# A change to a kernel

A Trainium2 kernel in raw Bass. Each change is traced through the code before it is run; then its result is given, and at the end why.

## The inputs

The reference program's inputs, by name, type and shape:

~~~text
x: float32 [3125, 64]
src: int32 [103125]
dst: int32 [103125]
edge_attr_3: float32 [103125, 3]
L0_gnn_W: float32 [64, 64]
L0_gnn_c: float32 [1]
L1_gnn_W: float32 [64]
L1_gnn_a: float32 [128]
L2_gnn_Wd1: float32 [3, 64]
L2_gnn_bd1: float32 [64]
L2_gnn_g1: float32 [64]
L2_gnn_b1: float32 [64]
L2_gnn_Wd2: float32 [64, 64]
L2_gnn_bd2: float32 [64]
L2_gnn_g2: float32 [64]
L2_gnn_b2: float32 [64]
L2_gnn_W1: float32 [64, 64]
L2_gnn_W2: float32 [64, 64]
L2_gnn_W3: float32 [64, 64]
L3_gnn_W1_l: float32 [64, 128]
L3_gnn_W1_r: float32 [64, 128]
L3_gnn_b1: float32 [128]
L3_gnn_W3_l: float32 [128, 64]
L3_gnn_W3_r: float32 [128, 64]
L3_gnn_b3: float32 [64]
~~~

## The kernel

This version passes the check below. Parts that the changes do not touch are left out, as marked.

~~~python
from contextlib import ExitStack
import concourse.bass as bass
import numpy as np
from concourse import mybir
P = 128
N = 3125
E = 103125
F = 64
NBK = -(-N // P)
NP = NBK * P
PADN = NP - 1
CT = 4
NCH = -(-E // (2 * CT * P))
NT = 2 * CT * NCH
# ... lines 15 to 22 stand in the diff
BIG = 1e30
ALU = mybir.AluOpType
ACT = mybir.ActivationFunctionType
AX = mybir.AxisListType
F32 = mybir.dt.float32
F16 = mybir.dt.float16
BF16 = mybir.dt.bfloat16
I32 = mybir.dt.int32
def tools(nc, ctx):
    used = []
# ... lines 33 to 36 left out
    def sb(name, shape, dt=F32):
        return ctx.enter_context(nc.sbuf_tensor(name, shape, dt))
    def ps(name, shape):
        return ctx.enter_context(nc.psum_tensor(name, shape, F32))
    def sem(name, pool_dma=False):
        if pool_dma:
            return nc.alloc_semaphore(name)
        used.append(ctx.enter_context(nc.semaphore(name)))
        return used[-1]
    return sb, ps, sem
def network_weights(nc, d, k, sb, sem):
# ... lines 48 to 53 left out
    wl, step, placed = sem("en_wl"), sem("en_step"), sem("en_placed")
# ... lines 55 to 64 left out
    def centre(dve, centred):
        then = Count(dve, step)
        V, TS = nc.vector, nc.vector.tensor_scalar
# ... lines 68 to 77 left out
        V.memset(mean1[:, :], 0.0).then_inc(centred, 1)
    def place(sp):
        sp.wait_ge(step, steps["centred"])
        for h in range(2):
            sp.dma_start(blk1[4 * h:4 * h + 4, h * F:(h + 1) * F], wd1[:, :]).then_inc(placed, 16)
            sp.dma_start(blk2[h * F:(h + 1) * F, h * F:(h + 1) * F], wd2[:, :]).then_inc(placed, 16)
            sp.dma_start(pc[h * F:(h + 1) * F, 4:5], bd2[:, :]).then_inc(placed, 16)
        sp.wait_ge(placed, 16 * 6)
    return load, centre, place, {"wd1": wd1}
WIN = 16
NW = NP // WIN
# ... lines 89 to 94 stand in the diff
        raw = sb("raw_ends", [P, 2, NG, P], I32)
        rawf = sb("raw_ends_f", [P, 2, NG, P], F32)
        cur = sb("dst_cur", [P, NT], I32)
        prev = sb("dst_prev", [P, NT], I32)
# ... lines 99 to 112 stand in the diff
        prod = sb("wd1_prod", [F, 10])
        gram = sb("wd1_gram", [P, 10])
        tps = ctx.enter_context(nc.psum_tensor("tps", [P, 2, 4, BANK], F32))
# ... lines 116 to 118 left out
        ready_f = sem("ends_float")
        turned = sem("ends_turned")
# ... lines 121 to 128 stand in the diff
        prods = sem("wd1_prods")
        gram_ready = sem("gram_ready")
# ... lines 131 to 136 left out
        load_weights, centre_weights, place_weights, w = network_weights(nc, d, k, sb, sem)
        full = NT // P
        rest = NT - full * P
        def spans(i):
            return tps[:, i, 2:4, :].rearrange("p a b -> p (a b)")[:, 0:NT]
        with nc.Block() as block:
            @block.tensor
            def _(pe):
                pe.wait_ge(ready_f, 2)
                for i in (1, 0):
                    for g in range(NG):
                        n = P if g < full else rest
                        last = nc.tensor.transpose(tps[:, i, g // 4, (g % 4) * P:(g % 4) * P + n],
                                                   rawf[0:n, i, g, :], k["ident"][0:n, 0:n])
                    last.then_inc(turned, 1)
                pe.wait_ge(sel_ready, 3)
                for i in range(2):
                    for h in range(2):
                        a, b = h * BANK, min(NT, (h + 1) * BANK)
# ... lines 156 to 171 stand in the diff
                act.wait_ge(formed, 1)
                nc.scalar.activation(form[:, 0, :], form[:, 0, :], ACT.Ln, bias=k["eps"][:, 0:1]).then_inc(lned, 1)
# ... lines 174 to 176 left out
            def _(dve):
                V, TT, TS, STT = (nc.vector, nc.vector.tensor_tensor, nc.vector.tensor_scalar,
                                  nc.vector.scalar_tensor_tensor)
                then = Count(dve, step)
                then(V.tensor_copy(ends[:, 0, :], k["ident"][:, 0:1].to_broadcast([P, P])))
                then(V.tensor_copy(ends[:, 1, :], k["ident"][:, P - 1:P].to_broadcast([P, P])))
                V.memset(cnt[:, :], 0.0).then_inc(sel_ready, 1)
                dve.wait_ge(loaded, 64)
                for i in range(2):
                    V.tensor_copy(rawf[:, i, 0:full, :], raw[:, i, 0:full, :])
                    V.tensor_copy(rawf[0:rest, i, full, :], raw[0:rest, i, full, :]).then_inc(ready_f, 1)
# ... lines 188 to 190 left out
                for h in range(2):
                    a, b = h * BANK, min(NT, (h + 1) * BANK)
                    V.tensor_copy(dst_col[:, a:b], tps[:, 1, h, 0:b - a]).then_inc(sel_ready, 1)
                dve.wait_ge(sel_ready, 3)
                dve.wait_ge(turned, 2)
# ... lines 196 to 202 stand in the diff
                        thr = k["win_first"][:, 2 * i + half:2 * i + half + 1]
# ... lines 204 to 216 stand in the diff
                for i in range(4):
                    TS(prod[:, o:o + 1], wt[:, i:i + 1], wt[:, i:i + 1], 1 / F, ALU.mult, ALU.mult)
# ... lines 219 to 225 stand in the diff
                then(V.tensor_copy(gram[:, :], tps[:, 1, 1, 0:10]))
                def g(i, j):
# ... lines 228 to 230 left out
                for i in range(3):
                    then(TS(form[:, i, :], attr[:, i, :], g(i, i), g(i, 3), ALU.mult, ALU.add))
                    for j in range(i + 1, 3):
                        then(STT(out=form[:, i, :], in0=attr[:, j, :], scalar=g(i, j), in1=form[:, i, :],
                                 op0=ALU.mult, op1=ALU.add))
                    then(TT(form[:, i, :], form[:, i, :], attr[:, i, :], ALU.mult))
                then(TT(form[:, 1, :], form[:, 1, :], form[:, 2, :], ALU.add))
# ... lines 238 to 259 stand in the diff
            @block.sync
            def _(sp):
                for i, t in enumerate((d["src"], d["dst"])):
                    v = t[1:EP + 1] if i else t[0:EP]
                    sp.dma_start(raw[:, i, 0:full, :],
                                 v[0:full * P * P].rearrange("(g p e) -> p g e", p=P, e=P)).then_inc(loaded, 16)
                    sp.dma_start(raw[0:rest, i, full, :],
                                 v[full * P * P:EP].rearrange("(p e) -> p e", e=P)).then_inc(loaded, 16)
# ... lines 268 to 287 left out
def constants(nc, k):
    with ExitStack() as ctx:
        _, _, sem = tools(nc, ctx)
# ... lines 291 to 297 stand in the diff
            def _(pool):
# ... lines 299 to 305 stand in the diff
                    G.memset(k[name][:, :], v).then_inc(made, 1)
                G.memset(k["ones16"][:, :], 1.0).then_inc(made, 1)
                pool.wait_ge(made, 7)
                def where(name, op, fill, base, pattern, mult):
                    return G.affine_select(out=k[name][:, :], in_=k[name][:, :], compare_op=op, fill=fill, base=base,
                                           pattern=pattern, channel_multiplier=mult)
                where("ident", ALU.not_equal, 1.0, 0, [[-1, P]], 1)
                where("upper", ALU.is_ge, 0.0, 0, [[1, P]], -1)
                where("is_pad", ALU.is_ge, 1.0, N - 1, [[-P, NBK]], -1)
                where("half_sel", ALU.is_ge, 0.0, 0, [[1, P]], -F).then_inc(made, 1)
                pool.wait_ge(made, 8)
# ... lines 317 to 326 stand in the diff
LN_EPS = 1e-5
M_MIN = 1e-16
SELF_NEAR = float(np.arcsinh(np.sqrt(M_MIN)))
# ... lines 330 to 333 left out
class Count:
    def __init__(self, eng, sem):
        self.eng, self.sem, self.n, self.at = eng, sem, 0, {}
    def __call__(self, ins, name=None):
        self.mark(ins, name)
        self.eng.wait_ge(self.sem, self.n)
# ... lines 340 to 353 left out
        last = nc.tensor.transpose(psum[0:width, b // 4, (b % 4) * P:(b % 4 + 1) * P], nodes[:, b, 0:width],
                                   k["ident"][:, :])
# ... lines 356 to 358 left out
        last = nc.tensor.transpose(psum[:, b // 7, (b % 7) * width:(b % 7 + 1) * width],
                                   cols[0:width, b * P:(b + 1) * P], k["ident"][0:width, 0:width])
    last.then_inc(last_sem, 1)
def norm_sq(nc, then, out, v, sq, name=None):
    then(nc.vector.tensor_tensor(sq[:, :, :], v, v, ALU.mult))
    then(nc.vector.tensor_reduce(out, sq[:, :, :], AX.X, ALU.add), name)
def limit_norm(nc, then, v, nrm, t, lim, c2=None):
# ... lines 366 to 379 left out
    then(nc.vector.scalar_tensor_tensor(out=out, in0=out, scalar=0.5, in1=small, op0=ALU.mult, op1=ALU.subtract))
# ... lines 381 to 392 left out
        sb, ps, sem = tools(nc, ctx)
# ... lines 394 to 554 left out
        sb, ps, sem = tools(nc, ctx)
        m = sb("pd_m", [P, 2, NP])
        root1 = sb("pd_root1", [P, 2, NP])
        cnt = sb("pd_cnt", [P, 2, NP])
        out = sb("pd_out", [P, 2, NP])
        top = sb("pd_top", [P, NP])
# ... lines 561 to 569 left out
        root, added, logs, masked_, lowered = (
            [sem(f"pd_{x}{c}") for c in range(2)] for x in ("root", "added", "logs", "masked", "lowered"))
        lhs_ready, loaded, stored, fixed = (
            [sem(f"pd_{x}{s}") for s in range(2)] for x in ("lhs_ready", "loaded", "stored", "fixed"))
        prods, used = sem("pd_prods"), sem("pd_used")
        top_zero, top_turned, top_taken, diag, row, row_out = (
            sem(f"pd_{x}") for x in ("top_zero", "top_turned", "top_taken", "diag", "row", "row_out"))
# ... lines 577 to 637 left out
                    nc.tensor.matmul(dn[:, b % 2, 0:P], k["ones"][:, :], dg[:, b % 2, :],
                                     start=True, stop=True).then_inc(row, 1)
# ... lines 640 to 701 left out
                nc.vector.tensor_scalar(off[:, :], k["ident"][:, :], -1.0, 1.0, ALU.mult, ALU.add).then_inc(not_diag, 1)
                nc.vector.tensor_scalar(self_near[:, :], k["ident"][:, :], SELF_NEAR - HALF_OFF, None,
                                        ALU.mult).then_inc(not_diag, 1)
# ... lines 705 to 732 left out
                    nc.vector.tensor_scalar(dg[:, b % 2, :], k["ident"][:, :], topc[:, b:b + 1], None,
                                            ALU.mult).then_inc(diag, 1)
def zero_sums(nc, k, acc, rows):
    for i, (a, w) in enumerate(SPANS):
        last = nc.tensor.matmul(acc[0:rows, i, 0:w], k["zeros"][:, 0:rows], k["zeros"][:, 0:w],
                                start=True, stop=False, skip_group_check=True)
# ... lines 739 to 741 left out
        sb, ps, sem = tools(nc, ctx)
        near = sb("ns_near", [P, 2, NP])
        cnt = sb("ns_cnt", [P, 2, NP])
# ... lines 745 to 747 left out
        acc = ps("ns_acc", [P, 7, BANK])
        near_loaded, cnt_loaded, zed, exped, val_ready, summed = (
            [sem(f"ns_{x}{s}") for s in range(2)]
            for x in ("near_loaded", "cnt_loaded", "zed", "exped", "val_ready", "summed"))
        weighed = [[sem(f"ns_weighed{s}_{c}") for c in range(2)] for s in range(2)]
        done = sem("ns_done")
# ... lines 754 to 828 left out
        sb, ps, sem = tools(nc, ctx)
# ... lines 830 to 889 left out
        sb, ps, sem = tools(nc, ctx)
# ... lines 891 to 895 left out
        copied, loaded, compared, reduced, summed, kept = (
            sem(f"te_{x}") for x in ("copied", "loaded", "compared", "reduced", "summed", "kept"))
# ... lines 898 to 921 left out
                nc.tensor.matmul(fp[:, 0:1], fall[:, :], k["ones"][:, 0:1], start=True, stop=True).then_inc(summed, 1)
def sort_edges(nc, d, k):
    with ExitStack() as ctx:
        sb, ps, sem = tools(nc, ctx)
# ... lines 926 to 929 left out
        hot = sb("so_hot", [P, NP], F16)
        base = sb("so_base", [P, NP])
        tmp = sb("so_tmp", [P, NP])
        place = sb("so_place", [P, NT])
        half = sb("so_half", [P, NT])
        aplace = sb("so_aplace", [P, NT])
        before = sb("so_before", [P, P], F16)
        rest = sb("so_rest", [P, P], F16)
# ... lines 938 to 941 left out
        acc = ps("so_acc", [P, 7, BANK])
        loaded, made, masks_ready, step, shifted = (
            sem(f"so_{x}") for x in ("loaded", "made", "masks_ready", "step", "shifted"))
        hots, used, ranked, counted, put, based = (
            sem(f"so_{x}") for x in ("hots", "used", "ranked", "counted", "put", "based"))
# ... lines 947 to 949 left out
        with nc.Block() as block:
            @block.sync
            def _(sp):
                falls = sp.value_load(k["unsorted"][0:1, 0:1], min_val=0, max_val=EP)
                with sp.If(falls > 0):
                    with nc.allow_non_contiguous_dma(reason="edge columns, on this path alone"):
# ... lines 956 to 958 left out
                        for h in range(2):
                            for j in range(3):
                                row = d["attr_given"][4 * h + j].rearrange("(t p) -> p t", p=P)
                                sp.dma_start(attr[:, j, h * HT:(h + 1) * HT], row).then_inc(loaded, 16)
            @block.tensor
            def _(pe):
                falls = pe.value_load(k["unsorted"][0:1, 0:1], min_val=0, max_val=EP)
                with pe.If(falls > 0):
                    def add(w, start):
                        for i, (a, n) in enumerate(SPANS):
                            last = nc.tensor.matmul(acc[:, i, 0:n], w, hot[:, a:a + n], start=start, stop=False,
                                                    skip_group_check=True)
# ... lines 971 to 977 left out
                    nc.tensor.matmul(acc[0:1, 6, BANK - 1:BANK], all_[:, 0:1], all_[:, 0:1], start=False, stop=True,
                                     skip_group_check=True).then_inc(counted, 1)
# ... lines 980 to 987 left out
            def _(pool):
                falls = pool.value_load(k["unsorted"][0:1, 0:1], min_val=0, max_val=EP)
                with pool.If(falls > 0):
                    G = nc.gpsimd
# ... lines 992 to 995 left out
                    G.affine_select(out=before[:, :], in_=before[:, :], compare_op=ALU.is_gt, fill=0.0, base=0,
                                    pattern=[[1, P]], channel_multiplier=-1)
                    G.affine_select(out=rest[:, :], in_=rest[:, :], compare_op=ALU.is_ge, fill=0.0, base=0,
                                    pattern=[[-1, P]], channel_multiplier=1).then_inc(masks_ready, 1)
# ... lines 1000 to 1009 left out
            def _(dve):
                falls = dve.value_load(k["unsorted"][0:1, 0:1], min_val=0, max_val=EP)
                with dve.If(falls > 0):
                    V, TT, TS = nc.vector, nc.vector.tensor_tensor, nc.vector.tensor_scalar
# ... lines 1014 to 1025 left out
                    first = then.n
                    with dve.Fori(0, NT) as t:
# ... lines 1028 to 1030 left out
                        TT(tmp[:, :], base[:, :], accv, ALU.add).then_inc(put, 1)
                        dve.wait_ge(put, t + 1)
                        TT(tmp[:, :], tmp[:, :], hot[:, :], ALU.mult).then_inc(step, 1)
                        dve.wait_ge(step, 2 * t + first + 1)
                        V.tensor_reduce(place[:, bass.ds(t, 1)], tmp[:, :], AX.X, ALU.add).then_inc(step, 1)
                        dve.wait_ge(step, 2 * t + first + 2)
# ... lines 1037 to 1039 left out
                    first = then.n
                    with dve.Fori(0, NT) as t:
                        dve.wait_ge(sent, 80 * t)
                        one = bass.ds(t, 1)
                        V.tensor_copy(vali[:, 0:1], srcs[:, one])
                        V.tensor_copy(vali[:, 1:2], dsts[:, one])
                        for j in range(3):
                            V.tensor_copy(val[:, 2 + j:3 + j], attr[:, j, one])
                            TS(pl[:, 2 + j:3 + j], aplace[:, one], float(j * (EP // 2)), None, ALU.add)
                        V.tensor_copy(pl[:, 0:1], place[:, one])
                        TS(pl[:, 1:2], place[:, one], 1.0, None, ALU.add).then_inc(shifted, 1)
# ... lines 1051 to 1150 stand in the diff
                for s in range(2):
                    sp.wait_ge(stored[s], 16 * (NGRP // 2))
            @block.gpsimd
            def _(pool):
                G = nc.gpsimd
                G.memset(sel[:, :, :], 1.0).then_inc(sel_made, 1)
                pool.wait_ge(sel_made, 1)
                G.affine_select(out=sel[:, :, :], in_=sel[:, :, :], compare_op=ALU.is_ge, fill=0.0, base=0,
                                pattern=[[P, NPW], [-NPW, P]], channel_multiplier=1).then_inc(sel_made, 1)
                pool.wait_ge(sel_made, 2)
                G.affine_select(out=sel[:, :, :], in_=sel[:, :, :], compare_op=ALU.is_ge, fill=0.0, base=NPW - 1,
# ... lines 1162 to 1168 stand in the diff
    act.wait_ge(dsem, at_["var"])
    nc.scalar.sqrt(nr, var).then_inc(asem, 1)
def attention_rows(nc, d, k):
    with ExitStack() as ctx:
        sb, ps, sem = tools(nc, ctx)
# ... lines 1174 to 1183 left out
        with nc.Block() as block:
            @block.sync
            def _(sp):
                sp.dma_start(wrow[:, :], d["W1"].unsqueeze(0).to_broadcast([P, F])).then_inc(loaded, 16)
                sp.dma_start(a2row[:, :], d["a1"][F:2 * F].unsqueeze(0).to_broadcast([P, F])).then_inc(loaded, 16)
                sp.dma_start(a1[:, :], d["a1"][0:F].unsqueeze(1)).then_inc(loaded, 16)
# ... lines 1190 to 1219 left out
def score_sums(nc, d, k):
    with ExitStack() as ctx:
        sb, ps, sem = tools(nc, ctx)
        cnt = sb("ss_cnt", [P, 2, NP])
# ... lines 1224 to 1226 left out
        acc = ps("ss_acc", [P, 7, BANK])
        loaded, relued, added, exped, val_ready, summed = (
# ... lines 1229 to 1232 left out
        done = sem("ss_done")
# ... lines 1234 to 1305 left out
        sb, ps, sem = tools(nc, ctx)
# ... lines 1307 to 1336 left out
                    then(nc.vector.tensor_tensor(den[:, lo:hi], rows[:, :, F], k["is_pad"][:, lo:hi], ALU.add))
# ... lines 1338 to 1387 left out
        sb, ps, sem = tools(nc, ctx)
# ... lines 1389 to 1423 left out
        passed = sem("es_sp_passed")
# ... lines 1425 to 1488 left out
                        last = nc.tensor.transpose(w2p[:, t * P:(t + 1) * P], got[:, s, t, 0:4 * F:2], k["ident"][:, :])
# ... lines 1490 to 1492 left out
                        last = nc.tensor.transpose(w3p[:, t * P:(t + 1) * P], got[:, s, t, 1:4 * F:2], k["ident"][:, :])
# ... lines 1494 to 1663 left out
def end_edges(nc, d, k):
    with ExitStack() as ctx:
        sb, ps, sem = tools(nc, ctx)
        col = sb("ee_col", [P, 10, NBK])
        cum, last_, first, stra, has, idf, t1, t2, nr, tot = (col[:, i, :] for i in range(10))
# ... lines 1669 to 1682 left out
        both = sb("ee_both", [P, 2, F])
        pp = ps("ee_pp", [P, 4, BANK])
        dsem, asem, loaded, prods, iotad, summed, spread_tops = (
            sem(f"ee_{x}") for x in ("dve", "act", "loaded", "prods", "iotad", "summed", "spread_tops"))
# ... lines 1687 to 1691 left out
        with nc.Block() as block:
# ... lines 1693 to 1697 left out
            def _(dve):
                then = Count(dve, dsem)
                steps["dve"] = then.at
                V, TT, TS = nc.vector, nc.vector.tensor_tensor, nc.vector.tensor_scalar
# ... lines 1702 to 1759 left out
                nc.tensor.matmul(pp[:, 0, 0:NBK], k["upper"][:, :], deg[:, :], start=True, stop=True)
                nc.tensor.matmul(pp[:, 1, 0:NBK], k["ones"][:, :], deg[:, :], start=True, stop=True).then_inc(prods, 1)
                pe.wait_ge(dsem, at_["there"])
                nc.tensor.matmul(pp[:, 2, 0:1], k["ones"][:, :], there[:, :], start=True, stop=True).then_inc(summed, 1)
                pe.wait_ge(dsem, at_["diag"])
                nc.tensor.matmul(pp[:, 3, 0:2 * F], k["ones"][:, :], diag[:, :, :].rearrange("p a f -> p (a f)"),
                                 start=True, stop=True).then_inc(spread_tops, 1)
# ... lines 1767 to 1787 left out
FIVE = 5
# ... lines 1789 to 1803 left out
def sum_neighbours(nc, d, k, tag, val, agg):
    with ExitStack() as ctx:
        sb, ps, sem = tools(nc, ctx)
        cnt = sb(f"{tag}_cnt", [P, FIVE, NP])
# ... lines 1808 to 1811 left out
        acc = ps(f"{tag}_acc", [P, FIVE, BANK])
        loaded, turned, copied, summed, taken = (
            [sem(f"{tag}_{x}{s}") for s in range(FIVE)] for x in ("loaded", "turned", "copied", "summed", "taken"))
        rest = agg
# ... lines 1816 to 1823 left out
        with nc.Block() as block:
# ... lines 1825 to 1833 left out
                    def copy(h, s):
                        act.wait_ge(summed[s], h)
                        for i, (a, w) in enumerate(SPANS):
                            act.wait_ge(turned[s], NS * h + i + 1)
                            nc.scalar.copy((ct16 if small else ct)[:, s, a:a + w],
                                           tp[:, i % 3, 0:w]).then_inc(copied[s], 1)
# ... lines 1840 to 1873 left out
            def _(dve):
                V, TT = nc.vector, nc.vector.tensor_tensor
# ... lines 1876 to 1896 left out
def sage_values(nc, d, k):
    with ExitStack() as ctx:
        sb, ps, sem = tools(nc, ctx)
        high = sb("sv_high", [P, NBK])
        most = sb("sv_most", [P, 1])
        row = ps("sv_row", [1, BANK])
        step, turned = sem("sv_step"), sem("sv_turned")
        steps = {}
        with nc.Block() as block:
            @block.vector
            def _(dve):
                then = Count(dve, step)
                steps["dve"] = then.at
                V, TS = nc.vector, nc.vector.tensor_scalar
# ... lines 1911 to 1922 left out
                nc.tensor.matmul(row[0:1, 0:P], most[:, 0:1], k["ident"][:, :],
                                 start=True, stop=True).then_inc(turned, 1)
# ... lines 1925 to 2000 left out
def sage_out(nc, d, k):
    with ExitStack() as ctx:
# ... lines 2003 to 2011 left out
        with nc.Block() as block:
            @block.vector
            def _(dve):
                then = Count(dve, dsem)
                steps["dve"] = then.at
                TT = nc.vector.tensor_tensor
# ... lines 2018 to 2030 left out
            def _(sp):
                sp.dma_start(b3[:, :], d["sb3"].unsqueeze(0).to_broadcast([P, F])).then_inc(loaded, 16)
# ... lines 2033 to 2037 left out
def graph_net_kernel(nc, d):
    for name, shape, dt in (("near", (NP, NP), F32),
                            ("counts_part", (NP * NPW, PART), F32), ("attrs", (8, EP // 2), F32),
                            ("starts", (2, EP // 2), BF16), ("w23", (NP, 2 * F), F32), ("top_plane", (P, EP // 2), F32),
                            ("rows", (EP, ROW), F32), ("src", (EP,), I32), ("dst", (EP + 1,), I32),
                            ("attr8", (8, EP // 2), F32)):
        d[name] = nc.dram_tensor(name, shape, dt, kind="Internal").ap()
    d["counts"] = d["counts_part"].rearrange("(r q) n -> r (q n)", q=NPW)
    k = {}
    with ExitStack() as ctx:
        def keep(stack, *what):
# ... lines 2049 to 2066 stand in the diff
            keep(dense, ("val", [P, NBK, W65], F32), ("toprow", [P, NP], F32), ("sdst", [P, 2, NBK], F32),
                 ("hT", [W66, 2, NP], F32))
# ... lines 2069 to 2116 left out
~~~

## The check

Each version is built for the chip and then run in the instruction-level simulator with its race detector on. The run must end, and the outputs must be finite and agree with the reference within bounds. A version can fail by a data race, a semaphore race, a deadlock, NaN or inf, wrong values, a read of memory that it has not written, or a refusal by the build. The simulator fills memory that was never written with NaN and refuses most reads of bytes that still belong to an earlier tile. The race detector takes semaphore waits and drains, with what follows from them, as order. Queue order serves between TensorE's matmuls and transposes, except in the row-tile case below; on another engine it does not order a compute instruction's write after an earlier compute instruction's read, whatever the distance. It also counts as data races, when nothing orders them, two engines on one PSUM bank and 32-partition quadrant, reads included; two matmuls from different row tiles of one tiling mode into one bank and quadrant; and two Pool instructions in which different Q7 cores both read or both write the same 16 partitions, the cores being counted from each operand's start partition. A wait on an engine's compute instruction covers its earlier compute instructions. Most reads of SBUF or PSUM bytes last written under another tensor's name are refused, padding included.

## Change 1, to the kernel above

~~~diff
--- before.py
+++ after.py
@@ -15,8 +15,6 @@
 HT = NT // 2
 EP = NT * P
 NG = -(-NT // P)
-NPAIR = NT // 2
-BITS = (NPAIR + 1).bit_length()
 BANK = 512
 SPANS = [(k * BANK, min(BANK, NP - k * BANK)) for k in range(-(-NP // BANK))]
 SHIFT = NP // 2
@@ -89,6 +87,10 @@
 PART = NP // (P // WIN)
 WPART = NW // 2
 NPW = P // WIN
+BATCH = 8
+NBATCH = -(-(NT + NW - 1) // BATCH)
+NITEM = NBATCH * BATCH
+HI = NITEM // 2
 def edge_tables(nc, d, k):
     with ExitStack() as ctx:
         sb, ps, sem = tools(nc, ctx)
@@ -99,14 +101,27 @@
         starts = sb("start_flags", [P, NT], BF16)
         src_col = sb("src_col", [P, NT])
         dst_col = sb("dst_col", [P, NT])
-        parti = sb("src_part", [P, NT], I32)
         below = sb("below", [P, NT], F32)
         ends = sb("end_rows", [P, 2, P])
         cnt = sb("cnt", [P, 4], F32)
-        cnti = sb("cnti", [P, 4], I32)
-        rng = sb("win_range", [P, 4], F32)
-        row = sb("win_row", [1, 4, NW])
-        rowi = sb("win_row_i", [1, NW], I32)
+        rng = sb("win_range", [P, 8], F32)
+        drops = sb("win_drops", [P, 2], F32)
+        dropi = sb("win_drop_i", [P, 2], I32)
+        here = sb("item_in_win", [P, 2, NITEM])
+        less = sb("item_below", [P, NITEM])
+        wnum = sb("win_number", [P, 2, 2, P])
+        win1 = sb("item_win", [P, NITEM])
+        tile = sb("item_tile", [P, NITEM])
+        pick = sb("item_pick", [P, 2, NITEM])
+        srci = sb("item_src", [P, NITEM])
+        dsti = sb("item_dst", [P, NITEM])
+        parti = sb("item_part", [P, NITEM], I32)
+        octal = sb("octal", [1, BATCH])
+        last_w = sb("item_last", [1, NITEM])
+        banki = sb("item_bank_i", [1, NITEM], I32)
+        bankf = sb("item_bank", [1, NBATCH, BATCH])
+        word = sb("batch_word", [1, NBATCH])
+        top = sb("batch_top", [1, NBATCH], I32)
         attr = sb("attr_planes", [P, 4, NT])
         form = sb("attr_form", [P, 4, NT])
         wt = sb("wd1_t", [F, 4])
@@ -121,8 +136,9 @@
         flags = sem("starts_ready")
         sel_ready = sem("end_rows_ready")
         spread_ = sem("ends_spread")
-        ranged = sem("ranges_ready")
-        rows_ready = sem("range_rows_ready")
+        ranged, started, spotted, based, placed, picked, unpicked, taken, listed, rows_ready = (
+            sem(x) for x in ("ranges_ready", "win_started", "win_spotted", "items_based", "items_placed", "items_picked",
+                             "picks_used", "items_taken", "items_listed", "drop_rows_ready"))
         planes = sem("attr_loaded")
         centred = sem("wd1_centred")
         w_turned = sem("wd1_turned")
@@ -156,16 +172,34 @@
                         last = nc.tensor.matmul(tps[:, i, 2 + h, 0:b - a], ends[:, i, :], dst_col[:, a:b],
                                                 start=True, stop=True)
                 last.then_inc(spread_, 1)
+                pe.wait_ge(ranged, 1)
+                nc.tensor.matmul(tps[:, 0, 0, 0:2], k["upper"][0:WPART, :], rng[0:WPART, 2:4], start=True, stop=True)
+                nc.tensor.matmul(tps[:, 0, 0, 2:3], k["ones"][0:WPART, :], rng[0:WPART, 2:3], start=True,
+                                 stop=True).then_inc(started, 1)
+                pe.wait_ge(spotted, 1)
+                for j in range(2):
+                    for q in range(2):
+                        for half in range(2):
+                            last = nc.tensor.matmul(tps[:, j, 2 + q, 0:HI], wnum[0:WPART, j, half, :],
+                                                    here[0:WPART, half, q * HI:(q + 1) * HI], start=half == 0, stop=half == 1)
+                last.then_inc(based, 1)
+                for half in range(2):
+                    last = nc.tensor.matmul(tps[0:1, 0, 1, half * WPART:(half + 1) * WPART], drops[0:WPART, half:half + 1],
+                                            k["ident"][0:WPART, 0:WPART], start=True, stop=True)
+                last.then_inc(rows_ready, 1)
+                for g in range(NG):
+                    n = P if g < full else rest
+                    pe.wait_ge(picked, g + 1)
+                    for i in range(2):
+                        for q in range(2):
+                            last = nc.tensor.matmul(tps[:, i, 2 + q, 0:HI], rawf[0:n, i, g, :],
+                                                    pick[0:n, g % 2, q * HI:(q + 1) * HI], start=g == 0, stop=g == NG - 1)
+                    last.then_inc(unpicked, 1)
                 pe.wait_ge(centred, 1)
                 nc.tensor.transpose(tps[0:F, 1, 0, 0:4], w["wd1"][0:4, :], k["ident"][0:4, 0:4]).then_inc(w_turned, 1)
                 pe.wait_ge(prods, 1)
                 nc.tensor.matmul(tps[:, 1, 1, 0:10], k["ones"][0:F, :], prod[:, :], start=True,
                                  stop=True).then_inc(gram_ready, 1)
-                pe.wait_ge(ranged, 1)
-                for j in range(4):
-                    last = nc.tensor.matmul(tps[0:1, 0, 0, j * WPART:(j + 1) * WPART], rng[0:WPART, j:j + 1],
-                                            k["ident"][0:WPART, 0:WPART], start=True, stop=True)
-                last.then_inc(rows_ready, 1)
             @block.scalar
             def _(act):
                 nc.scalar.preload_act_table_set("natural_log_exp_and_others")
@@ -196,7 +230,6 @@
                 for h in range(2):
                     a, b = h * BANK, min(NT, (h + 1) * BANK)
                     then(V.tensor_copy(src_col[:, a:b], tps[:, 0, h, 0:b - a]))
-                centre_weights(dve, centred)
                 dve.wait_ge(spread_, 1)
                 for i, end in enumerate((1, 0)):
                     for half in range(2):
@@ -204,13 +237,64 @@
                         j = 2 * i + half
                         then(TS(below[:, :], spans(end), thr, None, ALU.is_lt))
                         then(V.tensor_reduce(cnt[:, j:j + 1], below[:, :], AX.X, ALU.add))
-                then(TS(cnt[:, 2:4], cnt[:, 2:4], 1.0, None, ALU.add))
-                then(V.tensor_copy(cnti[:, :], cnt[:, :]))
-                then(TS(cnti[:, :], cnti[:, :], 1, None, ALU.arith_shift_right))
-                then(V.tensor_copy(rng[:, :], cnti[:, :]))
-                then(TS(rng[:, 0:2], rng[:, 0:2], float(NPAIR - 1), None, ALU.min))
-                then(TT(rng[:, 2:4], rng[:, 2:4], rng[:, 0:2], ALU.subtract))
-                TS(rng[:, 2:4], rng[:, 2:4], 1.0, None, ALU.max).then_inc(ranged, 1)
+                then(TS(rng[:, 0:2], cnt[:, 0:2], float(NT - 1), None, ALU.min))
+                then(TT(rng[:, 2:4], cnt[:, 2:4], rng[:, 0:2], ALU.subtract))
+                then(TS(rng[:, 2:4], rng[:, 2:4], 1.0, None, ALU.max))
+                V.memset(octal[:, 0:1], 1.0).then_inc(ranged, 1)
+                dve.wait_ge(started, 1)
+                then(V.tensor_copy(rng[:, 6:8], tps[:, 0, 0, 0:2]))
+                then(TT(rng[:, 7:8], rng[:, 7:8], tps[:, 0, 0, 2:3], ALU.add))
+                then(TT(rng[:, 4:6], rng[:, 6:8], rng[:, 2:4], ALU.subtract))
+                for half in range(2):
+                    then(TS(less[:, :], k["iota_item"][:, :], rng[:, 6 + half:7 + half], None, ALU.is_lt))
+                    then(STT(out=here[:, half, :], in0=k["iota_item"][:, :], scalar=rng[:, 4 + half:5 + half],
+                             in1=less[:, :], op0=ALU.is_ge, op1=ALU.mult))
+                then(TS(drops[:, :], rng[:, 6:8], float(BATCH - 1), None, ALU.add))
+                then(V.tensor_copy(dropi[:, :], drops[:, :]))
+                then(TS(dropi[:, :], dropi[:, :], 3, None, ALU.arith_shift_right))
+                then(V.tensor_copy(drops[:, :], dropi[:, :]))
+                then(TT(rng[:, 0:2], rng[:, 0:2], rng[:, 4:6], ALU.subtract))
+                for half in range(2):
+                    then(V.tensor_copy(wnum[:, 0, half, :], rng[:, half:half + 1].to_broadcast([P, P])))
+                    then(TS(wnum[:, 1, half, :], k["win_first"][:, 2 + half:3 + half].to_broadcast([P, P]), 1 / WIN, None,
+                            ALU.mult))
+                V.memset(octal[:, 1:2], float(8)).then_inc(spotted, 1)
+                dve.wait_ge(based, 1)
+                both = [tps[:, j, 2:4, 0:HI] for j in range(2)]
+                halves = lambda t: t.rearrange("p (a b) -> p a b", b=HI)
+                then(V.tensor_copy(halves(win1[:, :]), both[1]))
+                then(TT(halves(tile[:, :]), halves(k["iota_item"][:, :]), both[0], ALU.add))
+                for g in range(NG):
+                    if g >= 2:
+                        dve.wait_ge(unpicked, g - 1)
+                    TS(pick[:, g % 2, :], tile[:, :], k["tile_no"][:, g:g + 1], None, ALU.is_equal).then_inc(picked, 1)
+                then(TS(last_w[:, :], win1[0:1, :], 0.0, None, ALU.is_equal))
+                then(STT(out=last_w[:, :], in0=last_w[:, :], scalar=float(NW), in1=win1[0:1, :], op0=ALU.mult, op1=ALU.add))
+                then(TS(last_w[:, :], last_w[:, :], -1.0, None, ALU.add))
+                then(V.tensor_copy(banki[:, :], last_w[:, :]))
+                then(TS(top[:, :], banki[:, BATCH - 1:NITEM:BATCH], 3, None, ALU.arith_shift_right))
+                then(TS(top[:, :], top[:, :], 3 * BATCH, None, ALU.logical_shift_left))
+                then(TS(banki[:, :], banki[:, :], BATCH - 1, None, ALU.bitwise_and))
+                for i in range(2, BATCH):
+                    then(V.memset(octal[:, i:i + 1], float(8**i)))
+                then(V.tensor_copy(bankf[:, :, :].rearrange("p a b -> p (a b)"), banki[:, :]))
+                then(TT(bankf[:, :, :], bankf[:, :, :], octal[:, :].unsqueeze(1).to_broadcast([1, NBATCH, BATCH]), ALU.mult))
+                then(V.tensor_reduce(word[:, :], bankf[:, :, :], AX.X, ALU.add))
+                then(V.tensor_copy(k["batches"][:, :], word[:, :]))
+                then(TT(k["batches"][:, :], k["batches"][:, :], top[:, :], ALU.bitwise_or))
+                dve.wait_ge(rows_ready, 1)
+                then(V.tensor_copy(k["drops"][:, :], tps[0:1, 0, 1, 0:NW]))
+                dve.wait_ge(unpicked, NG)
+                then(V.tensor_copy(halves(srci[:, :]), both[0]))
+                then(V.tensor_copy(halves(dsti[:, :]), both[1]))
+                then(TS(parti[:, :], srci[:, :], 5243.0, None, ALU.mult))
+                then(TS(parti[:, :], parti[:, :], 21, None, ALU.arith_shift_right))
+                then(STT(out=less[:, :], in0=win1[:, :], scalar=-float(WIN), in1=dsti[:, :], op0=ALU.mult, op1=ALU.add))
+                then(TS(less[:, :], less[:, :], float(WIN), float(NPW), ALU.add, ALU.mult))
+                then(TT(k["row_key"][:, :], less[:, :], parti[:, :], ALU.add))
+                then(TS(tile[:, :], parti[:, :], -float(PART), -float(SHIFT), ALU.mult, ALU.add))
+                then(TT(k["col_key"][:, :], tile[:, :], srci[:, :], ALU.add))
+                centre_weights(dve, centred)
                 dve.wait_ge(w_turned, 1)
                 then(V.tensor_copy(wt[:, :], tps[0:F, 1, 0, 0:4]))
                 o = 0
@@ -219,7 +303,6 @@
                     if i < 3:
                         TS(prod[:, o + 1:o + 4 - i], wt[:, i + 1:4], wt[:, i:i + 1], 2 / F, ALU.mult, ALU.mult)
                     o += 4 - i
-                then(V.memset(row[:, 3, :], 0.0))
                 V.memset(k["src_idx"][:, NT:NT + 2 * CT], 0).then_inc(prods, 1)
                 then(V.tensor_copy(k["src_idx"][:, 0:NT], src_col[:, :]))
                 dve.wait_ge(gram_ready, 1)
@@ -238,22 +321,6 @@
                 then(STT(out=form[:, 0, :], in0=form[:, 0, :], scalar=g(3, 3), in1=form[:, 1, :],
                          op0=ALU.add, op1=ALU.add))
                 TS(form[:, 0, :], form[:, 0, :], 0.0, None, ALU.max).then_inc(formed, 1)
-                dve.wait_ge(rows_ready, 1)
-                then(V.tensor_copy(row[:, 0:2, :].rearrange("p a b -> p (a b)"), tps[0:1, 0, 0, 0:2 * NW]))
-                then(V.tensor_tensor_scan(row[:, 2, :], row[:, 1, :], row[:, 3, :], 0.0, ALU.add, ALU.add))
-                then(TT(row[:, 2, :], row[:, 2, :], row[:, 1, :], ALU.subtract))
-                then(TT(row[:, 2, :], row[:, 2, :], row[:, 0, :], ALU.subtract))
-                then(V.tensor_copy(k["pairs"][:, :], row[:, 0, :]))
-                for j, shift in ((1, BITS), (2, 2 * BITS)):
-                    then(V.tensor_copy(rowi[:, :], row[:, j, :]))
-                    then(TS(rowi[:, :], rowi[:, :], shift, None, ALU.logical_shift_left))
-                    then(TT(k["pairs"][:, :], k["pairs"][:, :], rowi[:, :], ALU.bitwise_or))
-                then(TS(parti[:, :], src_col[:, :], 5243.0, None, ALU.mult))
-                then(TS(parti[:, :], parti[:, :], 21, None, ALU.arith_shift_right))
-                then(STT(out=k["row_key"][:, :], in0=dst_col[:, :], scalar=float(NPW), in1=parti[:, :],
-                         op0=ALU.mult, op1=ALU.add))
-                then(TS(below[:, :], parti[:, :], -float(PART), -float(SHIFT), ALU.mult, ALU.add))
-                then(TT(k["col_key"][:, :], below[:, :], src_col[:, :], ALU.add))
                 dve.wait_ge(rooted, 1)
                 for i in range(3):
                     TT(attr[:, i, :], attr[:, i, :], form[:, 3, :], ALU.mult).then_inc(scaled, 1)
@@ -291,7 +358,8 @@
         made, io_made = sem("consts_made"), sem("iota_made")
         ioi = ctx.enter_context(nc.sbuf_tensor("iota_i", [P, NP], I32))
         iop = ctx.enter_context(nc.sbuf_tensor("iota_p", [P, P], I32))
-        iob = ctx.enter_context(nc.sbuf_tensor("iota_b", [P, NW], I32))
+        iob = ctx.enter_context(nc.sbuf_tensor("iota_b", [P, NITEM], I32))
+        iot = ctx.enter_context(nc.sbuf_tensor("iota_t", [P, NG], I32))
         iow = ctx.enter_context(nc.sbuf_tensor("iota_w", [P, 4], I32))
         with nc.Block() as block:
             @block.gpsimd
@@ -299,7 +367,8 @@
                 G = nc.gpsimd
                 G.iota(ioi[:, :], pattern=[[1, NP]], base=-SHIFT, channel_multiplier=0).then_inc(io_made, 1)
                 G.iota(iop[:, :], pattern=[[1, P]], base=0, channel_multiplier=0).then_inc(io_made, 1)
-                G.iota(iob[:, :], pattern=[[P, NW]], base=0, channel_multiplier=0).then_inc(io_made, 1)
+                G.iota(iob[:, :], pattern=[[1, NITEM]], base=0, channel_multiplier=0).then_inc(io_made, 1)
+                G.iota(iot[:, :], pattern=[[P, NG]], base=0, channel_multiplier=1).then_inc(io_made, 1)
                 G.iota(iow[:, :], pattern=[[WIN, 2], [WIN * WPART, 2]], base=0, channel_multiplier=WIN).then_inc(io_made, 1)
                 for name, v in (("ones", 1.0), ("ident", 0.0), ("upper", 1.0), ("is_pad", 0.0), ("half_sel", -BIG),
                                 ("zeros", 0.0)):
@@ -317,10 +386,11 @@
                 where("half_sel", ALU.is_ge, 0.0, F - 1, [[-1, P]], F)
             @block.vector
             def _(dve):
-                dve.wait_ge(io_made, 4)
+                dve.wait_ge(io_made, 5)
                 nc.vector.tensor_copy(k["iota16"][:, :], ioi[:, :])
                 nc.vector.tensor_copy(k["iota_blk"][:, :], iop[:, :])
-                nc.vector.tensor_copy(k["blk_first"][:, :], iob[:, :])
+                nc.vector.tensor_copy(k["iota_item"][:, :], iob[:, :])
+                nc.vector.tensor_copy(k["tile_no"][:, :], iot[:, :])
                 nc.vector.tensor_copy(k["win_first"][:, :], iow[:, :])
 EPS = 1e-15
 CLIP = 0.98
@@ -1051,100 +1121,101 @@
                     dve.wait_ge(sent, 80 * NT)
 GW = 4
 NGRP = NW // GW
-RING = 8
+RING = 3
+assert NBATCH % RING == 0 and NW % (2 * GW) == 0
 ONE = PART
 assert NCH // 2 == NGRP
 def counts(nc, d, k):
     with ExitStack() as ctx:
         sb, ps, sem = tools(nc, ctx)
-        src_hot = sb("src_hot", [P, RING, 2, PART + 2], F16)
-        dst_hot = sb("dst_hot", [P, RING, 2, P], F16)
+        src_hot = sb("src_hot", [P, RING, BATCH, PART + 2], F16)
+        dst_hot = sb("dst_hot", [P, RING, BATCH, P], F16)
         cbuf = sb("cbuf", [P, 2, GW, PART + 2])
         sel = sb("deg_sel", [P, NPW, P])
         degp = sb("deg_part", [P, NW])
         nil = sb("nil_row", [1, BANK], F16)
+        none = sb("nil_bank", [P, PART + 1])
         acc = ps("acc", [P, 2 * GW, BANK])
         nil_made = sem("nil_made")
-        hot, used, summed, sel_made, deg_got, deg_summed = (
-            sem(x) for x in ("hot", "hot_used", "win_summed", "sel_made", "deg_got", "deg_summed"))
+        hot, used, added, sel_made, deg_got, deg_summed, cleared, passed = (
+            sem(x) for x in ("hot", "hot_used", "batch_added", "sel_made", "deg_got", "deg_summed", "bank_cleared",
+                             "win_passed"))
         drained, stored = ([sem(f"{x}{s}") for s in range(2)] for x in ("banks_drained", "counts_stored"))
-        def window(eng, b, i):
-            word = eng.value_load(k["pairs"][0:1, bass.ds(GW * b + i, 1)], min_val=0, max_val=2**31 - 1)
-            first = (word & 2**BITS - 1).with_bounds(min_val=0, max_val=NPAIR - 1)
-            n = (word >> BITS & 2**BITS - 1).with_bounds(min_val=1, max_val=NPAIR)
-            done = (word >> 2 * BITS & 2**(BITS + 2) - 1).with_bounds(min_val=0, max_val=3 * NPAIR)
-            return eng.snap(first), eng.snap((first + n).with_bounds(min_val=1, max_val=NPAIR)), eng.snap(done)
         with nc.Block() as block:
             @block.vector
             def _(dve):
                 V, TS = nc.vector, nc.vector.tensor_scalar
                 V.memset(nil[:, :], 0.0).then_inc(nil_made, 1)
+                V.memset(none[:, :], 0.0).then_inc(nil_made, 1)
                 V.memset(src_hot[:, :, :, PART:PART + 2], 1.0).then_inc(used, RING)
-                def hots(b, i):
-                    p0, p1, done = window(dve, b, i)
-                    with dve.Fori(p0, p1) as t:
-                        slot = dve.snap((done + t) % RING)
-                        dve.wait_ge(used, done + t + 1)
-                        for j in range(2):
-                            TS(dst_hot[:, bass.ds(slot, 1), j, :], k["iota_blk"][:, :].unsqueeze(1),
-                               k["blk_first"][:, bass.ds(GW * b + i, 1)], k["row_key"][:, bass.ds(2 * t + j, 1)],
-                               ALU.add, ALU.is_equal)
-                            last = TS(src_hot[:, bass.ds(slot, 1), j, 0:PART], k["iota16"][:, 0:PART].unsqueeze(1),
-                                      k["col_key"][:, bass.ds(2 * t + j, 1)], None, ALU.is_equal)
-                        last.then_inc(hot, 1)
                 dve.wait_ge(used, RING)
-                with dve.Fori(0, NGRP) as b:
-                    for i in range(GW):
-                        hots(b, i)
+                with dve.Fori(0, NBATCH // RING) as h:
+                    for s in range(RING):
+                        b = RING * h + s
+                        dve.wait_ge(used, b + 1)
+                        for i in range(BATCH):
+                            TS(dst_hot[:, s, i, :].unsqueeze(1), k["iota_blk"][:, :].unsqueeze(1),
+                               k["row_key"][:, bass.ds(BATCH * b + i, 1)], None, ALU.is_equal)
+                            TS(src_hot[:, s, i, 0:PART].unsqueeze(1), k["iota16"][:, 0:PART].unsqueeze(1),
+                               k["col_key"][:, bass.ds(BATCH * b + i, 1)], None, ALU.is_equal).then_inc(hot, 1)
                 dve.wait_ge(deg_summed, 1)
                 V.tensor_copy(k["deg"][:, :], acc[:, 0, 0:NBK])
             @block.tensor
             def _(pe):
-                def adds(b, s, i):
-                    p0, p1, done = window(pe, b, i)
-                    bank = GW * s + i
-                    nc.tensor.matmul(acc[:, bank, 0:PART + 1], nil[:, 0:P], nil[:, 0:PART + 1], start=True, stop=False,
-                                     skip_group_check=True)
-                    with pe.Fori(p0, p1) as t:
-                        slot = pe.snap((done + t) % RING)
-                        pe.wait_ge(hot, done + t + 1)
-                        for j in range(2):
-                            last = nc.tensor.matmul(acc[:, bank, 0:PART + 1], dst_hot[:, bass.ds(slot, 1), j, :],
-                                                    src_hot[:, bass.ds(slot, 1), j, 0:PART + 1],
+                pe.wait_ge(nil_made, 2)
+                for bank in range(2 * GW):
+                    last = nc.tensor.matmul(acc[:, bank, 0:PART + 1], nil[:, 0:P], nil[:, 0:PART + 1], start=True,
+                                            stop=False, skip_group_check=True)
+                last.then_inc(cleared, 2 * GW)
+                pe.wait_ge(cleared, 2 * GW)
+                with pe.Fori(0, NBATCH // RING) as h:
+                    for s in range(RING):
+                        b = RING * h + s
+                        word = pe.value_load(k["batches"][0:1, bass.ds(b, 1)], min_val=0, max_val=2**31 - 1)
+                        banks = [(word >> 3 * i & 7).with_bounds(min_val=0, max_val=7) for i in range(BATCH)]
+                        newest = ((word >> 3 * BATCH << 3) + banks[BATCH - 1]).with_bounds(min_val=0, max_val=NW - 1)
+                        pe.wait_ge(cleared, newest + 1)
+                        for i in range(BATCH):
+                            if i % 4 == 0:
+                                pe.wait_ge(hot, BATCH * b + i + 4)
+                            last = nc.tensor.matmul(acc[:, bass.ds(banks[i], 1), 0:PART + 1], dst_hot[:, s, i, :],
+                                                    src_hot[:, s, i, 0:PART + 1],
                                                     start=False, stop=False, skip_group_check=True)
-                        last.then_inc(used, 1)
-                    nc.tensor.matmul(acc[0:1, bank, BANK - 1:BANK], k["ones16"][:, 0:1], k["ones16"][:, 0:1],
-                                     start=False, stop=True, skip_group_check=True).then_inc(summed, 1)
-                pe.wait_ge(nil_made, 1)
-                with pe.Fori(0, NGRP // 2) as h:
-                    for s in range(2):
-                        pe.wait_ge(drained[s], 2 * h)
-                        for i in range(GW):
-                            adds(2 * h + s, s, i)
+                            if i == BATCH - 1:
+                                last.then_inc(used, 1)
+                        nc.tensor.matmul(acc[0:1, 0, BANK - 1:BANK], nil[:, 0:1], nil[:, 0:1], start=False, stop=False,
+                                         skip_group_check=True).then_inc(added, 1)
                 for s in range(2):
-                    pe.wait_ge(drained[s], NGRP)
+                    pe.wait_ge(drained[s], NW // 2)
                 pe.wait_ge(deg_got, NGRP)
                 pe.wait_ge(sel_made, 3)
+                pe.wait_ge(cleared, NW + 2 * GW)
                 for q in range(NPW):
                     last = nc.tensor.matmul(acc[:, 0, 0:NBK], sel[:, q, :], degp[:, q:NW:NPW],
                                             start=q == 0, stop=q == NPW - 1)
                 last.then_inc(deg_summed, 1)
             @block.scalar
             def _(act):
+                act.wait_ge(nil_made, 2)
                 with act.Fori(0, NGRP // 2) as h:
                     for s in range(2):
+                        g = 2 * h + s
                         act.wait_ge(stored[s], 16 * h)
-                        act.wait_ge(deg_got, 2 * h + s)
-                        for j in range(2):
-                            act.wait_ge(summed, GW * (2 * h + s) + 2 * j + 2)
-                            nc.scalar.copy(cbuf[:, s, 2 * j:2 * j + 2, 0:PART + 1],
-                                           acc[:, GW * s + 2 * j:GW * s + 2 * j + 2, 0:PART + 1])\
-                              .then_inc(drained[s], 1)
+                        act.wait_ge(deg_got, g)
+                        act.sem_inc(passed, 1)
+                        for i in range(GW):
+                            bank = GW * s + i
+                            ready = act.value_load(k["drops"][0:1, bass.ds(GW * g + i, 1)], min_val=1, max_val=NBATCH)
+                            act.wait_ge(added, ready)
+                            act.sem_inc(passed, 1)
+                            nc.scalar.copy(cbuf[:, s, i, 0:PART + 1], acc[:, bank, 0:PART + 1]).then_inc(drained[s], 1)
+                            act.wait_ge(drained[s], GW * h + i + 1)
+                            nc.scalar.copy(acc[:, bank, 0:PART + 1], none[:, :]).then_inc(cleared, 1)
             @block.sync
             def _(sp):
                 with sp.Fori(0, NGRP // 2) as h:
                     for s in range(2):
-                        sp.wait_ge(drained[s], 2 * h + 2)
+                        sp.wait_ge(drained[s], GW * h + GW)
                         sp.dma_start(d["counts_part"][bass.ds((2 * h + s) * GW * P, GW * P), :]
                                      .rearrange("(w p) n -> p w n", p=P),
                                      cbuf[:, s, :, 0:PART]).then_inc(stored[s], 16)
@@ -1162,7 +1233,7 @@
                                 pattern=[[-P, NPW], [NPW, P]], channel_multiplier=-1).then_inc(sel_made, 1)
                 with pool.Fori(0, NGRP // 2) as h:
                     for s in range(2):
-                        pool.wait_ge(drained[s], 2 * h + 2)
+                        pool.wait_ge(drained[s], GW * h + GW)
                         G.tensor_copy(degp[:, bass.ds(GW * (2 * h + s), GW)].unsqueeze(2),
                                       cbuf[:, s, :, PART:PART + 1]).then_inc(deg_got, 1)
 def finish_norm(nc, act, dsem, at_, asem, nr, var):
@@ -2049,18 +2120,20 @@
             for name, shape, dt in what:
                 k[name] = stack.enter_context(nc.sbuf_tensor(name, shape, dt))
         keep(ctx, ("ident", [P, P], F32), ("ones", [P, P], F32), ("upper", [P, P], F32), ("zeros", [P, BANK], F32),
-             ("ones16", [P, 2], F16), ("is_pad", [P, NBK], F32), ("half_sel", [2, P], F32), ("blk_first", [P, NW], F32),
+             ("ones16", [P, 2], F16), ("is_pad", [P, NBK], F32), ("half_sel", [2, P], F32),
              ("win_first", [P, 4], F32),
              ("src_idx", [P, NT + 2 * CT], I32), ("deg", [P, NBK], F32), ("x", [P, NBK, F], F32), ("cc", [P, 5], F32),
              ("unsorted", [1, 1], I32),
              ("many", [1, 1], I32), ("w1x", [P, NBK, F], F32), ("blk1", [8, P], F32), ("blk2", [P, P], F32),
              ("avg", [P, P], F32), ("pc", [P, 5], F32), ("eps", [P, 1], F32))
         with ExitStack() as build:
-            keep(build, ("iota16", [P, NP], F16), ("iota_blk", [P, P], F16))
+            keep(build, ("iota16", [P, NP], F16), ("iota_blk", [P, P], F16), ("iota_item", [P, NITEM], F32),
+                 ("tile_no", [P, NG], F32))
             constants(nc, k)
             take_edges(nc, d, k)
             sort_edges(nc, d, k)
-            keep(build, ("row_key", [P, NT], F32), ("col_key", [P, NT], F32), ("pairs", [1, NW], I32))
+            keep(build, ("row_key", [P, NITEM], F32), ("col_key", [P, NITEM], F32), ("batches", [1, NBATCH], I32),
+                 ("drops", [1, NW], I32))
             edge_tables(nc, d, k)
             counts(nc, d, k)
         with ExitStack() as dense:
~~~

### Trace

1. The diff, in order.
- Constants: `NPAIR` and `BITS` go. `BATCH = 8`, `NBATCH`, `NITEM` and `HI` arrive.
- `edge_tables` buffers: item tiles replace the pair rows. There are ten semaphores, `ranged` to `rows_ready`.
- `edge_tables` PE: new products in `tps` banks (0,0), (0,1) and (0..1, 2..3). The old range product goes.
- `edge_tables` DVE: item ranges, picks, batch words, drops and keys. `centre_weights` moves later. The pair packing goes.
- `constants`: `iota_b` becomes [P, NITEM], `iot` is new, and the wait rises to 5.
- `counts`: `RING = 3`. `src_hot`/`dst_hot` become batches, and `none`, `added`, `cleared` and `passed` are new. PE loops over batches, ACT drains and zeroes each bank, and SP and Pool waits go to `GW * h + GW`.
- `graph_net_kernel`: `row_key`/`col_key` become [P, NITEM]. `batches`, `drops`, `iota_item` and `tile_no` are kept.

2. Numbers. NP = 3200, NCH = 101, NT = 808, NG = 7 (full 6, rest 40), NW = 200, PART = 400, WPART = 100, NGRP = 50. NBATCH = ceil(1007/8) = 126, NITEM = 1008, HI = 504. 126 % 3 = 0, 200 % 8 = 0 and 101 // 2 = 50, so the asserts hold.

3. Do the items fit in 1008? For window w, f is the number of tiles whose last dst is below 16w, and e is the number whose first dst is below 16(w+1). In sorted order at most one tile straddles a border, so e_w - f_(w+1) is 0 or 1. The sum is at most 808 + 199 = 1007. An empty window forced to one item by `1.0, None, ALU.max` has e_w = f_(w+1), so its extra item stays within the same bound. This closes.

4. Prefixes. `k["upper"][0:WPART, :]` keeps 1 where column >= row, so bank (0,0) columns 0:2 are inclusive sums and column 2 is the first half's total. The second `start=True` in that bank clears bits, not data (the Trainium skill's PSUM page), and nothing accumulates later on columns 0:2. PE waits `ranged`, whose memset follows the waited `then` calls, and DVE waits `started`. No hazard remains.

5. Items to tiles. `here` is one-hot over windows. `wnum` j=0 carries first - start, and j=1 carries w+1, since `win_first` column 2+half is 16(p+1) + 1600·half. The eight matmuls write 504 columns each into four separate banks, which DVE finished reading in the `below` passes. An item past the total keeps tile = item >= 808. Group 6 uses only `pick[0:40]`, tiles 768 to 807, so it picks nothing.

6. Pick ring. For g = 2, `dve.wait_ge(unpicked, g - 1)` asks for 1, the end of group 0 in slot 0. For g = 6 it asks for 5, the end of group 4. PE waits `picked` g+1. At g = 0 its start overwrites banks whose reads `then` already waited on. Groups 5 (K = 128) and 6 (K = 40) add to the same bytes in queue order. Both start at row 0, so they are not separate row tiles, and matmuls complete in program order. DVE reads only after `dve.wait_ge(unpicked, NG)`.

7. Keys. An unused item has win1 = 0 and src = dst = 0, so `row_key` = 16·8 + 0 = 128, outside 0..127. An edge in another window gives at most -8+7 = -1 or at least 128. The largest product is 3199·5243 = 16772357, below 2^24. `col_key` lies in -1600..-1201 for valid edges, matching `iota16[:, 0:PART]`.

8. Batch word. The eight 3-bit fields sum to at most 2^24 - 1, exact in fp32. The top is at most 24 << 24, ORed as int32 and below 2^31. `octal` 0 and 1 are set by the memsets carrying `ranged` and `spotted`. The rest are set before the multiply, whose inputs `then` orders. `drops` = (end + 7) >> 3 lies in 1..126, as the load's bounds say. The bank (0,1) rows are read after `rows_ready`.

9. Constants. Five iotas increment `io_made` and DVE waits 5. `iob` has shape [P, NITEM], matching `iota_item`, and `iot` gives 128g + p. Growth in SBUF is about 60 KB in `edge_tables`, and the total cannot be formed with lines omitted.

10. Hot ring in `counts`. `used` starts at 3 from the memset. Batch 3 waits 4, which the end of batch 0 supplies. Batch 125 waits 126. PE waits `hot` 8b+4 and 8b+8, four items at a time, and each increment sits on the item's second TS. The slots are ordered.

11. Could the drain deadlock? PE waits `cleared` >= newest + 1. It starts at 8 and gains one per cleared window, so window 8 waits 9, window 0 cleared. Every window has at least one item, so window newest-8 ends at or before item 8b. Its drop is at most b, already added. The padded last batch uses window 199 and obeys the same bound. The last value is 208, awaited as `NW + 2 * GW`. No cycle exists.

12. Do sums survive ACT's zeroing? The opening `start=True` matmul sets bits in columns 0:401, and ACT writes neither set nor clear them (PSUM page). Later `start=False` adds therefore land on the zeros. Each bank's adds come after its clear by step 11. `drained[s]` reaches 4h+i+1 per copy, which matches the ACT, SP and Pool waits, and reaches 100 at the end.

13. The marker after each batch is `nc.tensor.matmul(acc[0:1, 0, BANK - 1:BANK], nil[:, 0:1], ...)` with `.then_inc(added, 1)`. It always writes bank 0, partition 0, whichever windows the batch held. The removed marker wrote `acc[0:1, bank, ...]`, the current window's bank, before its drain. Can ACT be in bank 0 while a later marker writes it?

14. First trips, taking about five items per window, with window 0 having at most 8. PE finishes batch 0, the marker raises `added` to 1, and `drops[0]` = 1. ACT passes `act.wait_ge(added, ready)` and reads `acc[:, 0, 0:401]`, then writes it with `none`. PE goes to batch 1, items 8..15, newest about 3. `pe.wait_ge(cleared, newest + 1)` asks for 4, and the initial 8 meets it. The `hot` waits depend on DVE alone, and `used` allows three batches without ACT. So the batch 1 marker writes bank 0, quadrant 0, with no wait that follows from ACT's read or clear.

15. Would another drop value help? If window 0 ends in batch c, ACT enters after marker c. Marker c+1 is ordered after ACT only if batch c+1 has newest >= 8. At roughly 1007/200 items per window a batch spans two or three windows, so it does not. The same recurs for windows 8, 16 and on: draining window 8 needs only its own batch, while following batches wait only for windows eight behind their newest, such as 2 or 3.

16. Do disjoint columns help? ACT uses 0..400 and the marker 511. The bank is shared and ACT's operand covers partitions 0..127, quadrant 0 included. The Trainium skill's PSUM page says a TensorE write and a ScalarE read or write in one bank and quadrant collide even at disjoint columns. The zero-valued operands do not remove the write.

17. Remaining places. The final `deg` product waits for every clear. `passed` is only incremented. Pool and SP read `cbuf` after `drained`, and ACT reuses it after `stored` and `deg_got`. Nothing else surfaces.

18. Weighing. The item tables, counts and drain progress hold. The fixed bank 0 marker is unordered against ACT's read and clear of bank 0 from the first drained window, independent of schedule. The forecast is a data race of the PSUM bank kind.

Verdict before the run: it fails with a data race (chance of passing: 6 in 100).

### Result

The version failed with a data race.

~~~text
PsumBankConflict: PSUM bank conflict (core 0): PE WRITE(acc) and the earlier Activation WRITE(acc) both use PSUM bank 0, partitions 0-31, and nothing orders them: the earlier instruction is Activation instruction #4 and engine PE is only synchronized with Activation instructions through #2.
Prior Instruction I-1543 : ACT TensorCopy wait:S[banks_drained0]>=R[Activation_tmp_1540] out=[dt.float32@acc_set:[[4096, 128], [1, 401]]] in=[dt.float32@nil_bank_set:[[401, 128], [1, 401]]]  update:S[bank_cleared]++1
Current Instruction I-1370 :  PE Matmult out=[dt.float32@acc_set+511:[[4096, 1], [1, 1]]] in=[dt.float16@nil_row_set:[[512, 1], [1, 1]], dt.float16@nil_row_set:[[512, 1], [1, 1]]] start_tensor_calc=False stop_tensor_calc=False tile_size=(32, 32) tile_position=(0, 0)  update:S[batch_added]++1
~~~

## Trying a fix

Step 14 already found this: I-1370 is the PE marker at `acc_set+511`, and I-1543 is ACT's clear from `none`, Activation instruction #4, while PE is synchronized only through #2. The marker needs a bank PE owns: the batch's newest window, which `cleared` and `added` guard.

~~~diff
--- before.py
+++ after.py
@@ -1184,5 +1184,6 @@
                             if i == BATCH - 1:
                                 last.then_inc(used, 1)
-                        nc.tensor.matmul(acc[0:1, 0, BANK - 1:BANK], nil[:, 0:1], nil[:, 0:1], start=False, stop=False,
+                        nc.tensor.matmul(acc[0:1, bass.ds(banks[BATCH - 1], 1), BANK - 1:BANK], nil[:, 0:1],
+                                         nil[:, 0:1], start=False, stop=False,
                                          skip_group_check=True).then_inc(added, 1)
                 for s in range(2):
~~~

The wait for `newest + 1` covers the previous clear of this bank, and ACT cannot drain the newest window before this marker raises `added`. Column 511 stays outside the counts. Counts and space stay the same. Risks are the register-held bank in a one-element output, faults in later code that the stop hid, and a last batch of padding alone, which would touch bank 7 after its drain; about 1007 items make that unlikely. Chance of passing: 82 in 100.

The patched version passed the check.

The run confirms that moving the marker to the newest window's bank removes the reported conflict and that the outputs agree; it was not run on a chip. The patch cures the fault for this input and gives up nothing: ACT's wait on `added` and PE's wait on `cleared` already order that bank. A last batch of padding alone would still add to bank 7 while window 199 drains. It needs 1000 items or fewer and was not tested.

## Why change 1 failed

The deciding rule, one bank and 32-partition quadrant even at disjoint columns, stands in the message and in the Trainium skill's PSUM page. By that page a chip would be harmed when the accesses overlap: error 1004, and the ScalarE write mostly dropped, so stale counts could stay in the bank. No chip run of this kernel shows it.

The old kernel's marker used the current `bank`: PE's wait on `drained[s]` put it after that bank's earlier drain, and its own increment released the next drain, which together protected it.

The trace in hindsight. The forecast was right. Steps 13 to 16 decided it: the fixed bank, the `cleared` wait that the initial 8 meets, and the quadrant rule; the message reports the clear rather than the read as the partner. Step 9 is false: "Growth in SBUF is about 60 KB in `edge_tables`". The printed tiles add 55552 bytes per partition and drop 7264, a net 48288. The patched version keeps the same buffers, so space is settled, as are the item tables and drain progress for this input. Step 11 shows progress but leaves open an all-padding batch writing bank 7 while window 199 drains; that depends on the edge data. No second fault appeared.

To carry over. When a matmul exists only to raise a semaphore, check which PSUM bank and quadrant its output occupies on every trip, and whether another engine reads or writes that bank and quadrant, even at other columns, with no wait to order the two.
